# A change to a kernel

A Trainium2 kernel in Tile for eight cores. Each change is traced through the code before it is run; then its result is given, and at the end why.

## The inputs

From the reference program:

~~~python
kernel_name = 'mk_vit_tower_postln_d1_tok_img256_r4_0890c2'
~~~

The reference program's inputs, by name, type and shape, before any split over the cores:

~~~text
x: bfloat16 [128, 64, 64, 64]
L0_tok_ln_q_w: bfloat16 [64]
L0_tok_ln_q_b: bfloat16 [64]
L0_tok_Wq: bfloat16 [64, 64]
L0_tok_ln_kv_w: bfloat16 [64]
L0_tok_ln_kv_b: bfloat16 [64]
L0_tok_Wkv: bfloat16 [128, 64]
L0_tok_proj_w: bfloat16 [64, 64]
L0_tok_proj_b: bfloat16 [64]
L0_attn_w_qkv: bfloat16 [64, 192]
L0_attn_w_proj: bfloat16 [64, 64]
L0_attn_b_proj: bfloat16 [64]
L0_attn_slopes: bfloat16 [8]
L0_ffn_router_w: bfloat16 [8, 64]
L0_ffn_w1: bfloat16 [8, 64, 64]
L0_ffn_b1: bfloat16 [8, 64]
L0_ffn_w2: bfloat16 [8, 64, 64]
L0_ffn_b2: bfloat16 [8, 64]
~~~

## The kernel

This version passes the check below. Lines that stand in the diff are not repeated here, as marked.

~~~python
import concourse.bass as bass
import concourse.tile as tile
from concourse import mybir
F32 = mybir.dt.float32
BF = mybir.dt.bfloat16
AF = mybir.ActivationFunctionType
OP = mybir.AluOpType
AX = mybir.AxisListType
NPAIR = 8
EPS = 1e-5
def input_shard_spec():
    return {"x": (("core_a", "core_b", "hbm"), None, None, None)}
def kernel(tc, ins, outs):
    nc = tc.nc
    V, S, G, T, SY = nc.vector, nc.scalar, nc.gpsimd, nc.tensor, nc.sync
    x = ins["x"]
    out = outs[0]
    from contextlib import ExitStack
    with ExitStack() as es:
        cst = es.enter_context(tc.tile_pool(name="cst", bufs=1))
        xp = es.enter_context(tc.tile_pool(name="xp", bufs=4))
# ... lines 22 to 35 stand in the diff
        G.memset(idf[:], 0.0)
        G.affine_select(out=idf[:], in_=idf[:], compare_op=OP.not_equal, fill=1.0, base=0,
                        pattern=[[-1, 128]], channel_multiplier=1)
        idb = C([128, 128], BF, "idb")
        V.tensor_copy(idb[:], idf[:])
        onesbd = C([128, 128], BF, "onesbd")
        G.memset(onesbd[:], 0.0)
        G.memset(onesbd[0:64, 0:64], 1.0 / 64)
        G.memset(onesbd[64:128, 64:128], 1.0 / 64)
        cbd = C([128, 128], F32, "cbd")
        V.tensor_sub(cbd[:], idf[:], onesbd[:])
        cbd_b = C([128, 128], BF, "cbd_b")
        V.tensor_copy(cbd_b[:], cbd[:])
        cbd2_b = C([128, 128], BF, "cbd2_b")
        V.tensor_scalar_mul(cbd2_b[:], cbd[:], 2.0)
        poolw = C([128, 128], BF, "poolw")
        V.tensor_scalar_mul(poolw[:], idf[:], 1.0 / 16)
        cdup = C([64, 128], F32, "cdup")
        V.tensor_copy(cdup[:, 0:64], cbd[0:64, 0:64])
        V.tensor_copy(cdup[:, 64:128], cbd[0:64, 0:64])
        hm16 = C([128, 16], F32, "hm16")
        G.memset(hm16[:], 1.0)
        G.affine_select(out=hm16[:], in_=hm16[:], compare_op=OP.is_ge, fill=0.0, base=0,
                        pattern=[[-8, 16]], channel_multiplier=1)
        G.affine_select(out=hm16[:], in_=hm16[:], compare_op=OP.is_ge, fill=0.0, base=7,
                        pattern=[[8, 16]], channel_multiplier=-1)
        hm8 = C([128, 8], F32, "hm8")
        V.tensor_add(hm8[:], hm16[:, 0:8], hm16[:, 8:16])
        hsw = C([128, 2, 32], BF, "hsw")
        G.memset(hsw[:], 0.0)
        stw = C([128, 2, 32], BF, "stw")
        G.memset(stw[:], 0.0)
        for hf in range(2):
            V.tensor_copy(hsw[:, hf, 16 * hf:16 * hf + 16], hm16[:])
            G.memset(stw[0:64, hf, 16 * hf:16 * hf + 8], 1.0 / 64)
            G.memset(stw[64:128, hf, 16 * hf + 8:16 * hf + 16], 1.0 / 64)
        hbd = C([128, 128], F32, "hbd")
        V.tensor_copy(hbd[:].rearrange("p (a d) -> p a d", d=8), hm16[:].unsqueeze(2).to_broadcast([128, 16, 8]))
        def load(ap, shape, name, eng=None):
            t = C(shape, BF, name)
            (eng or S).dma_start(out=t[:], in_=ap)
            return t
        names = ["L0_tok_ln_q_w", "L0_tok_ln_q_b", "L0_tok_ln_kv_w", "L0_tok_ln_kv_b", "L0_tok_proj_b", "L0_attn_b_proj"]
        vecs = C([128, 6], BF, "vecs")
        b1raw = C([128, 4], BF, "b1raw")
        with nc.allow_non_contiguous_dma(reason="tiny vectors"):
            for i, nm in enumerate(names):
                for d in range(2):
                    S.dma_start(out=vecs[64 * d:64 * d + 64, i:i + 1], in_=ins[nm].rearrange("(p o) -> p o", o=1))
            S.dma_start(out=b1raw[:], in_=ins["L0_ffn_b1"].rearrange("(a b) f -> (b f) a", b=2))
        vf = C([128, 6], F32, "vf")
        V.tensor_copy(vf[:], vecs[:])
        b1 = C([128, 4], F32, "b1")
        V.tensor_copy(b1[:], b1raw[:])
        lnqw, lnqb, lnkw, lnkb, projb, bproj = [vf[:, i:i + 1] for i in range(6)]
        wkv = load(ins["L0_tok_Wkv"][:, :], [128, 64], "wkv")
        wq = load(ins["L0_tok_Wq"][:, :], [64, 64], "wq")
        prj = load(ins["L0_tok_proj_w"][:, :], [64, 64], "prj")
        wqkv = load(ins["L0_attn_w_qkv"][:, :], [64, 192], "wqkv")
        wpj = load(ins["L0_attn_w_proj"][:, :], [64, 64], "wpj")
        rw = load(ins["L0_ffn_router_w"][:, :], [8, 64], "rw")
        w1r = C([128, 8, 64], BF, "w1r")
        for d in range(2):
            S.dma_start(out=w1r[64 * d:64 * d + 64, :, :], in_=ins["L0_ffn_w1"].rearrange("e c f -> c e f"))
        w2r = C([128, 4, 64], BF, "w2r")
        S.dma_start(out=w2r[:], in_=ins["L0_ffn_w2"].rearrange("(a b) f c -> (b f) a c", b=2))
        b2r = load(ins["L0_ffn_b2"][:, :], [8, 64], "b2r")
        slop = C([128, 8], BF, "slop")
        S.dma_start(out=slop[:], in_=ins["L0_attn_slopes"].rearrange("(o h) -> o h", o=1).to_broadcast([128, 8]))
        nsl = C([128, 8], F32, "nsl")
        V.tensor_scalar_mul(nsl[:], slop[:], -1.0)
        def transpose_sb(src, rows, cols, name, dup=1):
            p = psA.tile([128, 128], BF, name="a", tag="a")
            T.transpose(p[0:cols, 0:rows], src, idb[0:rows, 0:rows])
            t = C([cols, dup * rows], F32, name)
            for d in range(dup):
                V.tensor_copy(t[:, d * rows:(d + 1) * rows], p[0:cols, 0:rows])
            return t
        def blockdiag(dst, ps, c0):
            G.memset(dst, 0.0)
            V.tensor_copy(dst[0:64, 0:64], ps[0:64, c0:c0 + 64])
            V.tensor_copy(dst[64:128, 64:128], ps[64:128, c0:c0 + 64])
        wkvT = transpose_sb(wkv[:], 128, 64, "wkvT")
        wkvTs = C([64, 128], F32, "wkvTs")
        V.tensor_scalar_mul(wkvTs[:], wkvT[:], lnkw[0:64])
        p = pa()
        T.matmul(p[:, 0:128], lhsT=cdup[:], rhs=wkvTs[:], start=True, stop=True)
        wk_bd = C([128, 128], BF, "wk_bd")
        blockdiag(wk_bd[:], p, 0)
        wv_bd = C([128, 128], BF, "wv_bd")
        G.memset(wv_bd[:], 0.0)
        wvv = wv_bd[:].rearrange("p (d i h) -> p i h d", i=2, h=8)
        for d in range(2):
            V.tensor_copy(wvv[64 * d:64 * d + 64, d, :, :], p[64 * d:64 * d + 64, 64:128].rearrange("p (h d) -> p h d", d=8))
        wqT = transpose_sb(wq[:], 64, 64, "wqT", dup=2)
        wqTs = C([64, 64], F32, "wqTs")
        V.tensor_scalar(wqTs[:], wqT[:, 0:64], lnqw[0:64], 0.125, op0=OP.mult, op1=OP.mult)
        p = pa()
        T.matmul(p[:, 0:64], lhsT=cdup[:], rhs=wqTs[:], start=True, stop=True)
        wq_bd = C([128, 128], BF, "wq_bd")
        blockdiag(wq_bd[:], p, 0)
        p = pa()
        T.matmul(p[:, 0:1], lhsT=wqT[:], rhs=lnqb[0:64], start=True, stop=True)
        bq = C([128, 1], F32, "bq")
        V.tensor_scalar_mul(bq[:], p[:, 0:1], 0.125)
        prjT = transpose_sb(prj[:], 64, 64, "prjT", dup=2)
        perm = C([64, 128], F32, "perm")
        V.tensor_copy(perm[:].rearrange("p (d i h) -> p i h d", i=2, h=8),
                      idf[0:64, 0:64].rearrange("p (h d) -> p h d", d=8).unsqueeze(1).to_broadcast([64, 2, 8, 8]))
        imk = C([128, 2], F32, "imk")
        for d in range(2):
            V.tensor_reduce(out=imk[:, d:d + 1], in_=hm16[:].rearrange("p (a i) -> p i a", i=2)[:, d, :], axis=AX.X, op=OP.add)
        prj_bd = C([128, 128], BF, "prj_bd")
        p = pa()
        idup = C([64, 128], F32, "idup")
        V.tensor_copy(idup[:, 0:64], idf[0:64, 0:64])
        V.tensor_copy(idup[:, 64:128], idf[0:64, 0:64])
        T.matmul(p[:, 0:64], lhsT=perm[:], rhs=prjT[:, 0:64], start=True, stop=True)
        for d in range(2):
            V.tensor_scalar_mul(prj_bd[:, 64 * d:64 * d + 64], p[:, 0:64], imk[:, d:d + 1])
        p = pa()
        wvTd = C([64, 128], F32, "wvTd")
        V.tensor_copy(wvTd[:, 0:64], wkvT[:, 64:128])
        V.tensor_copy(wvTd[:, 64:128], wkvT[:, 64:128])
        T.matmul(p[:, 0:1], lhsT=wvTd[:], rhs=lnkb[0:64], start=True, stop=True)
        bv = C([128, 1], F32, "bv")
        V.tensor_copy(bv[:], p[:, 0:1])
        p = pa()
        T.matmul(p[:, 0:1], lhsT=prjT[:], rhs=bv[0:64], start=True, stop=True)
        cprj = C([128, 1], F32, "cprj")
        V.tensor_add(cprj[:], p[:, 0:1], projb)
        wf = C([64, 192], F32, "wf")
        V.tensor_copy(wf[:], wqkv[:])
        lq_bd = C([128, 128], BF, "lq_bd")
        lk_bd = C([128, 128], BF, "lk_bd")
        lkv_bd = C([128, 256], BF, "lkv_bd")
        p = pa()
        T.matmul(p[:, 0:192], lhsT=idup[:], rhs=wf[:], start=True, stop=True)
        blockdiag(lq_bd[:], p, 0)
        blockdiag(lk_bd[:], p, 64)
        V.tensor_copy(lkv_bd[:, 0:128], lk_bd[:])
        blockdiag(lkv_bd[:, 128:256], p, 128)
        lqh = C([128, 8, 128], BF, "lqh")
        hcol = C([128, 8, 128], BF, "hcol")
        G.memset(hcol[:], 1.0)
# ... lines 181 to 187 stand in the diff
        wpc = C([128, 64], F32, "wpc")
        V.tensor_copy(wpc[:], p[:, 0:64])
        wpc_bd = C([128, 128], BF, "wpc_bd")
# ... lines 191 to 203 stand in the diff
        G.iota(jm[64:128], pattern=[[0, 1]], base=0, channel_multiplier=1, allow_small_or_imprecise_dtypes=True)
        irow = C([128, 64], F32, "irow")
        G.iota(irow[:], pattern=[[1, 64]], base=0, channel_multiplier=0, allow_small_or_imprecise_dtypes=True)
        dif = C([128, 64], F32, "dif")
        V.tensor_scalar(dif[:], irow[:], jm[:], 0.0, op0=OP.subtract, op1=OP.max)
        lm = C([128, 8, 64], F32, "lm")
        for h in range(8):
            S.activation(lm[:, h, :], dif[:], AF.Exp, scale=nsl[:, h:h + 1])
        V.tensor_scalar_mul(lm[:], lm[:], SC)
        for d in range(2):
            G.affine_select(out=lm[64 * d:64 * d + 64], in_=lm[64 * d:64 * d + 64], compare_op=OP.is_ge, fill=0.0, base=0,
                            pattern=[[0, 8], [1, 64]], channel_multiplier=-1)
        nslp = C([128, 1], F32, "nslp")
        ntmp = C([128, 8], F32, "ntmp")
        V.tensor_mul(ntmp[:], nsl[:], hm8[:])
        V.tensor_reduce(out=nslp[:], in_=ntmp[:], axis=AX.X, op=OP.add)
        qdt = C([128, 64], F32, "qdt")
        S.activation(qdt[:], irow[:], AF.Exp, scale=nslp[:])
        V.tensor_scalar_mul(qdt[:], qdt[:], SC)
        icol = C([128, 4], F32, "icol")
        for k, b0 in enumerate((64, 128, 192, 64)):
            G.iota(icol[:, k:k + 1], pattern=[[0, 1]], base=b0, channel_multiplier=-1, allow_small_or_imprecise_dtypes=True)
        V.tensor_scalar_max(icol[:], icol[:], 0.0)
        kdt = C([128, 4, 8], F32, "kdt")
        for k in range(4):
            S.activation(kdt[:, k, :], nsl[:], AF.Exp, scale=icol[:, k:k + 1])
        G.memset(kdt[64:128, 0, :], 0.0)
        G.memset(kdt[64:128, 3, :], 0.0)
        kdf = C([128, 4, 16, 8], F32, "kdf")
        for d in range(2):
            V.tensor_copy(kdf[:, :, 8 * d:8 * d + 8, :], kdt[:].unsqueeze(3).to_broadcast([128, 4, 8, 8]))
        w1p = C([128, 2, 4, 128], BF, "w1p")
        G.memset(w1p[:], 0.0)
        for d in range(2):
            V.tensor_copy(w1p[64 * d:64 * d + 64, d, :, :], w1r[64 * d:64 * d + 64].rearrange("p (a b) f -> p a (b f)", b=2))
        w2c = C([128, 4, 64], BF, "w2c")
        for a in range(4):
            p = psA.tile([128, 128], BF, name="a", tag="a")
            T.transpose(p[0:64, :], w2r[:, a, :], idb[:])
            w2T = C([64, 128], F32, "w2T%d" % a)
            V.tensor_copy(w2T[:], p[0:64, :])
            p2 = pa()
            T.matmul(p2[:, 0:64], lhsT=w2T[:], rhs=cdup[:, 0:64], start=True, stop=True)
            V.tensor_copy(w2c[:, a, :], p2[:, 0:64])
        rwT = transpose_sb(rw[:], 8, 64, "rwT")
        p = pa()
        T.matmul(p[:, 0:8], lhsT=idup[:], rhs=rwT[:], start=True, stop=True)
        rw_bd = C([128, 16], BF, "rw_bd")
        G.memset(rw_bd[:], 0.0)
        V.tensor_copy(rw_bd[0:64, 0:8], p[0:64, 0:8])
        V.tensor_copy(rw_bd[64:128, 8:16], p[64:128, 0:8])
        b2T = transpose_sb(b2r[:], 8, 64, "b2T")
        b2Td = C([64, 2, 16], F32, "b2Td")
        V.memset(b2Td[:], 0.0)
        V.tensor_copy(b2Td[:, 0, 0:8], b2T[:])
        V.tensor_copy(b2Td[:, 1, 8:16], b2T[:])
        b2c = C([16, 2, 64], BF, "b2c")
        for d in range(2):
            p = pa()
            T.matmul(p[0:16, 0:64], lhsT=b2Td[:, d, :], rhs=cdup[:, 0:64], start=True, stop=True)
            V.tensor_copy(b2c[:, d, :], p[0:16, 0:64])
# ... lines 265 to 304 stand in the diff
            qrs = wk.tile([128, 256], F32, name="qrs", bufs=1)
            rsqrt(qrs[:], qvp[:, 0:256], qrs[:])
            qn = wk.tile([128, 256], F32, name="qn", bufs=1)
# ... lines 308 to 355 stand in the diff
            G.tensor_mul(aw[:], er[:], rs[:].unsqueeze(1).to_broadcast([128, 16, 32]))
            awd = dr.tile([128, 512], BF, name="awd")
# ... lines 358 to 376 stand in the diff
            hf = wk.tile([128, 256], F32, name="hf", bufs=1)
            V.tensor_add(hf[:], h_ps[:, 0:256], pool_f[:])
            hhi = wk.tile([128, 256], BF, name="hhi")
# ... lines 380 to 386 stand in the diff
            lk = wk.tile([128, 256], BF, name="lk")
# ... lines 388 to 394 stand in the diff
            vtk = wk.tile([128, 2, 128], BF, name="vtk")
            S.copy(vtk[:], kv_ps[:].rearrange("p (c k) -> p c k", c=2)[:, :, 128:256])
            kdc = wk.tile([128, 4, 128], BF, name="kdc")
# ... lines 398 to 438 stand in the diff
                                 rhs=qbd[r0:r0 + 64, :, b0:b0 + 64], start=True, stop=True)
                    pm = ch.tile([128, 8, 64], BF, name="pm")
# ... lines 441 to 474 stand in the diff
            lg = wk.tile([128, 8, 8], F32, name="lg")
            V.tensor_copy(lg[:].rearrange("p a b -> p (a b)"), lg_ps[:, 0:64])
            m8 = wk.tile([128, 8, 8], F32, name="m8")
            for a in range(8):
                V.max(out=m8[:, a, :], in_=lg[:, a, :])
            sel = wk.tile([128, 8, 8], F32, name="sel")
# ... lines 481 to 487 stand in the diff
            V.tensor_reduce(out=z[:], in_=le[:], axis=AX.X, op=OP.add)
            lt = wk.tile([128, 8, 8], F32, name="lt")
            V.tensor_mul(lt[:], le[:], sel[:])
            den = wk.tile([128, 8], F32, name="den")
            V.tensor_reduce(out=den[:], in_=lt[:], axis=AX.X, op=OP.add)
            V.scalar_tensor_tensor(den[:], in0=z[:], scalar=1e-12, in1=den[:], op0=OP.mult, op1=OP.max)
            V.reciprocal(den[:], den[:])
# ... lines 495 to 501 stand in the diff
            ctd = dr.tile([16, 512], BF, name="ctd")
            SY.dma_start(out=ctd[:], in_=ct[:].rearrange("p k q -> p (k q)"))
            cb = wk.tile([128, 4, 2, 512], BF, name="cb", bufs=1)
            srcv = ctd[:].rearrange("(i a b) n -> b a i n", i=2, a=4)
# ... lines 506 to 584 stand in the diff
~~~

## The check

Each version is built for the chip and then run in the instruction-level simulator with its race detector on. The run must end, and the outputs must be finite and agree with the reference within bounds. A version can fail by a data race, a semaphore race, a deadlock, NaN or inf, wrong values, a read of memory that it has not written, or a refusal by the build. The simulator fills memory that was never written with NaN and refuses most reads of bytes that still belong to an earlier tile. Tile gives a tile its slot at its first write; tiles of one tag take their slots in the order in which the code first writes them, while other ready work may be reordered; a deadlock over slots is found when the kernel is built.

## Change 1, to the kernel above

~~~diff
--- before.py
+++ after.py
@@ -22,14 +22,16 @@
         wk = es.enter_context(tc.tile_pool(name="wk", bufs=2))
         ch = es.enter_context(tc.tile_pool(name="ch", bufs=4))
         dr = es.enter_context(tc.tile_pool(name="dr", bufs=2, space=bass.MemoryType.DRAM))
-        psA = es.enter_context(tc.tile_pool(name="psA", bufs=3, space=bass.MemoryType.PSUM))
-        psB = es.enter_context(tc.tile_pool(name="psB", bufs=2, space=bass.MemoryType.PSUM))
-        psH = es.enter_context(tc.tile_pool(name="psH", bufs=1, space=bass.MemoryType.PSUM))
+        psA = es.enter_context(tc.tile_pool(name="psA", bufs=2, space=bass.MemoryType.PSUM))
+        psD = es.enter_context(tc.tile_pool(name="psD", bufs=2, space=bass.MemoryType.PSUM))
+        psS = es.enter_context(tc.tile_pool(name="psS", bufs=1, space=bass.MemoryType.PSUM))
+        psL = es.enter_context(tc.tile_pool(name="psL", bufs=1, space=bass.MemoryType.PSUM))
         psY = es.enter_context(tc.tile_pool(name="psY", bufs=1, space=bass.MemoryType.PSUM))
+        psO = es.enter_context(tc.tile_pool(name="psO", bufs=1, space=bass.MemoryType.PSUM))
         def pa(name="a", dt=F32, n=512):
             return psA.tile([128, n], dt, name=name, tag="a")
-        def pb(name="b"):
-            return psB.tile([128, 512], F32, name=name, tag="b")
+        def pd(name="d"):
+            return psD.tile([128, 512], F32, name=name, tag="d")
         def C(shape, dt, name):
             return cst.tile(shape, dt, name=name)
         idf = C([128, 128], F32, "idf")
@@ -181,7 +183,6 @@
         for pat, bs, in (([[-1, 8], [0, 2], [1, 8], [0, 8]], 0),):
             G.affine_select(out=hcol[:], in_=hcol[:], compare_op=OP.is_equal, fill=0.0, base=bs, pattern=pat, channel_multiplier=0)
         V.tensor_mul(lqh[:], lq_bd[:].unsqueeze(1).to_broadcast([128, 8, 128]), hcol[:])
-        wvT = transpose_sb(wqkv[:, 128:192], 64, 64, "lwvT", dup=2)
         wpjT = transpose_sb(wpj[:], 64, 64, "wpjT", dup=2)
         p = pa()
         T.matmul(p[:, 0:64], lhsT=wpjT[:], rhs=cdup[:, 0:64], start=True, stop=True)
@@ -191,13 +192,6 @@
         G.memset(wpc_bd[:], 0.0)
         for d in range(2):
             V.tensor_copy(wpc_bd[64 * d:64 * d + 64, 64 * d:64 * d + 64], wpc[64 * d:64 * d + 64, :])
-        wpm = C([64, 8, 64], F32, "wpm")
-        for h in range(8):
-            V.tensor_scalar_mul(wpm[:, h, :], wpc[0:64, :], hm8[0:64, h:h + 1])
-        p = pa()
-        T.matmul(p[:], lhsT=wvT[:], rhs=wpm[:].rearrange("p a b -> p (a b)"), start=True, stop=True)
-        mp = C([128, 512], BF, "mp")
-        V.tensor_copy(mp[:], p[:])
         SC = 8.0 ** -0.5
         jm = C([128, 1], F32, "jm")
         G.iota(jm[0:64], pattern=[[0, 1]], base=0, channel_multiplier=1, allow_small_or_imprecise_dtypes=True)
@@ -265,40 +259,69 @@
         epsc = C([128, 1], F32, "epsc")
         V.memset(epsc[:], EPS)
         LNEXP = "natural_log_exp_and_others"
-        xts, sqs, abcs, hps, h2s, cbs = {}, {}, {}, {}, {}, {}
+        st = {}
         def rsqrt(out_, in_, tmp, scale=1.0):
             S.activation(tmp, in_, AF.Ln, bias=epsc[:], scale=scale)
             S.activation(out_, tmp, AF.Exp, scale=-0.5)
         def XV(t):
             return t[:].rearrange("p (ph i pw j) -> p i j ph pw", ph=16, i=4, pw=16, j=4)
+        def load_x(pr):
+            xt = xp.tile([128, 4096], BF, name="xt", tag="xt")
+            sq = xp.tile([128, 4096], BF, name="sq", tag="sq", bufs=2)
+            src = x[2 * pr:2 * pr + 2].rearrange("b c h w -> (b c) (h w)")
+            np_ = 4 if pr == 0 else 1
+            for k in range(np_):
+                w = 4096 // np_
+                SY.dma_start(out=xt[:, w * k:w * k + w], in_=src[:, w * k:w * k + w])
+            st[pr] = dict(xt=xt, sq=sq)
         def gL(pr):
-            xt = xp.tile([128, 4096], BF, name="xt", tag="xt", bufs=3)
-            SY.dma_start(out=xt[:], in_=x[2 * pr:2 * pr + 2].rearrange("b c h w -> (b c) (h w)"))
-            sq = xp.tile([128, 4096], BF, name="sq", tag="sq", bufs=2)
-            xts[pr], sqs[pr] = xt, sq
+            yield 0.0
+            load_x(pr)
             for k in range(4):
+                yield 0.3 + 0.1 * k
                 sl = slice(1024 * k, 1024 * k + 1024)
-                G.tensor_mul(sq[:, sl], xt[:, sl], xt[:, sl])
-                yield
-        def chunkmm(dst, lhsT, src, j, first=True, last=True):
+                xt, sq = st[pr]["xt"], st[pr]["sq"]
+                (V if pr == 0 and k % 2 else G).tensor_mul(sq[:, sl], xt[:, sl], xt[:, sl])
+        def chunkmm(dst, lhsT, src, j):
             for i in range(4):
                 T.matmul(dst[:, i * 128:(i + 1) * 128], lhsT=lhsT, rhs=src[:, i, :, 2 * j:2 * j + 2, :],
-                         start=(first and i == 0), stop=(last and i == 3), skip_group_check=True)
-        def gA(pr):
-            xv, sv = XV(xts[pr]), XV(sqs[pr])
+                         start=(i == 0), stop=(i == 3), skip_group_check=True)
+        def gA1(pr):
+            yield 0.05
+            d = st[pr]
+            xv, sv = XV(d["xt"]), XV(d["sq"])
             pl = pa("pl")
             for n in range(16):
                 T.matmul(pl[:, 0:256], lhsT=poolw[:], rhs=xv[:, n // 4, n % 4, :, :], start=(n == 0), stop=(n == 15), skip_group_check=True)
-            pool_f = wk.tile([128, 256], F32, name="pool_f")
-            S.activation(pool_f[:], pl[:, 0:256], AF.Identity, bias=cprj[:])
             pool_b = wk.tile([128, 256], BF, name="pool_b")
             S.copy(pool_b[:], pl[:, 0:256])
-            hps[pr] = pool_f
-            yield
+            pool_f = wk.tile([128, 256], F32, name="pool_f", bufs=3)
+            S.activation(pool_f[:], pl[:, 0:256], AF.Identity, bias=cprj[:])
+            d["pool_f"] = pool_f
+            yield 0.15
             qst = pa("qst")
             T.matmul(qst[:, 0:256], lhsT=cbd_b[:], rhs=pool_b[:], start=True, stop=True)
             qsq = wk.tile([128, 256], BF, name="qsq")
             S.activation(qsq[:], qst[:, 0:256], AF.Square)
+            def stat(src, name):
+                dst = pa(name)
+                for hf in range(2):
+                    for i in range(4):
+                        for g in range(4):
+                            j = 4 * hf + g
+                            T.matmul(dst[32 * g:32 * g + 32, i * 128:(i + 1) * 128],
+                                     lhsT=stw[:, hf, :], rhs=src[:, i, :, 2 * j:2 * j + 2, :],
+                                     start=(hf == 0 and i == 0), stop=(hf == 1 and i == 3), skip_group_check=True)
+                return dst
+            yield 0.25
+            mean_ps = stat(xv, "mean")
+            msq = wk.tile([128, 512], F32, name="msq", bufs=1)
+            S.activation(msq[:], mean_ps[:], AF.Square)
+            yield 0.45
+            ex2_ps = stat(sv, "ex2")
+            var = wk.tile([128, 512], F32, name="var", bufs=1)
+            V.tensor_sub(var[:], ex2_ps[:], msq[:])
+            yield 0.66
             qvp = pa("qvp")
             T.matmul(qvp[:, 0:256], lhsT=onesbd[:], rhs=qsq[:], start=True, stop=True)
             T.matmul(qvp[:, 256:512], lhsT=wq_bd[:], rhs=pool_b[:], start=True, stop=True)
@@ -308,48 +331,39 @@
             V.tensor_mul(qn[:], qvp[:, 256:512], qrs[:])
             qb = wk.tile([128, 256], BF, name="qb")
             V.tensor_scalar_add(qb[:], qn[:], bq[:])
-            yield
-            mean_ps = pb("mean")
-            ex2_ps = pb("ex2")
-            for (dst, src, w) in ((mean_ps, xv, stw), (ex2_ps, sv, stw)):
-                for hf in range(2):
-                    for i in range(4):
-                        for g in range(4):
-                            j = 4 * hf + g
-                            T.matmul(dst[32 * g:32 * g + 32, i * 128:(i + 1) * 128],
-                                     lhsT=w[:, hf, :], rhs=src[:, i, :, 2 * j:2 * j + 2, :],
-                                     start=(hf == 0 and i == 0), stop=(hf == 1 and i == 3), skip_group_check=True)
-                yield
-            msq = wk.tile([128, 512], F32, name="msq", bufs=1)
-            S.activation(msq[:], mean_ps[:], AF.Square)
-            var = wk.tile([128, 512], F32, name="var")
-            V.tensor_sub(var[:], ex2_ps[:], msq[:])
+            d["qb"] = qb
+            yield 0.7
             rst = wk.tile([128, 512], F32, name="rst")
             rsqrt(rst[:], var[:], var[:])
-            yield
-            s_ps = pb("s")
+            d["rst"] = rst
+        def gA2(pr):
+            d = st[pr]
+            xv, qb, rst = XV(d["xt"]), d["qb"], d["rst"]
+            s_ps = psS.tile([128, 512], F32, name="s", tag="s")
             for j in range(8):
-                kp = pa("kp")
+                yield 0.02 + 0.05 * j
+                kp = pd("kp")
                 chunkmm(kp, wk_bd[:], xv, j)
                 pkq = ch.tile([128, 16, 32], BF, name="pkq")
                 V.tensor_mul(pkq[:], kp[:].rearrange("p (n q) -> p n q", n=16),
                              qb[:, 32 * j:32 * j + 32].unsqueeze(1).to_broadcast([128, 16, 32]))
                 T.matmul(s_ps[32 * (j % 4):32 * (j % 4) + 32, :], lhsT=hsw[:, j // 4, :],
                          rhs=pkq[:].rearrange("p n q -> p (n q)"), start=(j // 4 == 0), stop=(j // 4 == 1), skip_group_check=True)
-                yield
+            yield 0.45
             ss = wk.tile([128, 16, 32], BF, name="ss")
             V.tensor_mul(ss[:].rearrange("p n q -> p (n q)"), s_ps[:], rst[:])
             mx = wk.tile([128, 32], BF, name="mx")
             V.tensor_reduce(out=mx[:], in_=ss[:].rearrange("p n q -> p q n"), axis=AX.X, op=OP.max)
             sd = wk.tile([128, 16, 32], BF, name="sd")
             V.tensor_sub(sd[:], ss[:], mx[:].unsqueeze(1).to_broadcast([128, 16, 32]))
-            yield
+            yield 0.6
             ee = wk.tile([128, 16, 32], BF, name="ee")
             S.activation(ee[:], sd[:], AF.Exp)
-            sm = wk.tile([128, 32], F32, name="sm")
-            V.tensor_reduce(out=sm[:], in_=ee[:].rearrange("p n q -> p q n"), axis=AX.X, op=OP.add)
+            sm = pd("sm")
+            for n in range(16):
+                T.matmul(sm[:, 0:32], lhsT=idb[:], rhs=ee[:, n, :], start=(n == 0), stop=(n == 15), skip_group_check=True)
             rs = wk.tile([128, 32], F32, name="rs")
-            V.reciprocal(rs[:], sm[:])
+            V.reciprocal(rs[:], sm[:, 0:32])
             er = wk.tile([128, 16, 32], F32, name="er", bufs=1)
             G.tensor_mul(er[:].rearrange("p n q -> p (n q)"), ee[:].rearrange("p n q -> p (n q)"), rst[:])
             aw = wk.tile([128, 16, 32], BF, name="aw")
@@ -358,19 +372,20 @@
             SY.dma_start(out=awd[:], in_=aw[:].rearrange("p n q -> p (n q)"))
             abc = wk.tile([128, 8, 512], BF, name="abc")
             src = awd[:].rearrange("(a i) t -> i a t", i=16)
-            for d in range(8):
-                SY.dma_start(out=abc[16 * d:16 * d + 16, :, :], in_=src)
-            abcs[pr] = abc
-            yield
-        def gB(pr):
-            xv, abc, pool_f = XV(xts[pr]), abcs[pr], hps[pr]
-            h_ps = psH.tile([128, 512], F32, name="h", tag="h")
+            for k in range(8):
+                SY.dma_start(out=abc[16 * k:16 * k + 16, :, :], in_=src)
+            d["abc"] = abc
+        def gB1(pr):
+            d = st[pr]
+            xv, abc, pool_f = XV(d["xt"]), d["abc"], d["pool_f"]
             av = wk.tile([128, 8, 16, 32], BF, name="av", bufs=1)
             for j in range(8):
-                vp = pa("vp")
+                yield 0.04 + 0.05 * j
+                vp = pd("vp")
                 chunkmm(vp, wv_bd[:], xv, j)
                 V.tensor_mul(av[:, j, :, :].rearrange("p n q -> p (n q)"), vp[:], abc[:, (j % 4) * 2 + j // 4, :])
-                yield
+            yield 0.45
+            h_ps = pd("h")
             for n in range(16):
                 T.matmul(h_ps[:, 0:256].rearrange("p (j q) -> p j q", j=8), lhsT=prj_bd[:], rhs=av[:, :, n, :], start=(n == 0),
                          stop=(n == 15), skip_group_check=True)
@@ -380,7 +395,7 @@
             S.copy(hhi[:], hf[:])
             hlo = wk.tile([128, 256], BF, name="hlo")
             V.scalar_tensor_tensor(hlo[:], in0=hf[:], scalar=bproj, in1=hhi[:], op0=OP.add, op1=OP.subtract)
-            yield
+            yield 0.55
             qk_ps = pa("qk")
             T.matmul(qk_ps[:, 0:256], lhsT=lq_bd[:], rhs=hhi[:], start=True, stop=True)
             T.matmul(qk_ps[:, 256:512], lhsT=lk_bd[:], rhs=hhi[:], start=True, stop=True)
@@ -388,7 +403,7 @@
             S.copy(lk[:], qk_ps[:, 256:512])
             qdc = wk.tile([128, 3, 64], BF, name="qdc")
             V.tensor_mul(qdc[:], qk_ps[:, 64:256].rearrange("p (b i) -> p b i", b=3), qdt[:].unsqueeze(1).to_broadcast([128, 3, 64]))
-            yield
+            yield 0.6
             kv_ps = pa("kvp")
             for c in range(2):
                 T.matmul(kv_ps[:, 256 * c:256 * c + 256], lhsT=hhi[:, 128 * c:128 * c + 128], rhs=lkv_bd[:], start=True, stop=True)
@@ -398,41 +413,29 @@
             V.tensor_mul(kdc[:, 0:3, :], kv_ps[:, 0:128].unsqueeze(1).to_broadcast([128, 3, 128]),
                          kdf[:, 0:3].rearrange("p k a d -> p k (a d)"))
             V.tensor_mul(kdc[:, 3, :], kv_ps[:, 256:384], kdf[:, 3].rearrange("p a d -> p (a d)"))
-            yield
-            st_ps = pa("st")
+            qbd = wk.tile([128, 8, 256], BF, name="qbd")
+            for hg in range(4):
+                yield 0.62 + 0.06 * hg
+                qp = pa("qp")
+                for k in range(2):
+                    T.matmul(qp[:, 256 * k:256 * k + 256], lhsT=lqh[:, 2 * hg + k, :], rhs=hhi[:], start=True, stop=True)
+                S.copy(qbd[:, 2 * hg:2 * hg + 2, :].rearrange("p a b -> p (a b)"), qp[:])
+            yield 0.85
+            st_ps = pd("st")
             T.matmul(st_ps[:, 0:384], lhsT=vtk[:, 0, :], rhs=kdc[:, 0:3, :].rearrange("p a b -> p (a b)"), start=True, stop=False, skip_group_check=True)
             T.matmul(st_ps[:, 256:384], lhsT=vtk[:, 1, :], rhs=kdc[:, 3, :], start=False, stop=True, skip_group_check=True)
             stm = wk.tile([128, 3, 128], BF, name="stm")
             V.tensor_mul(stm[:], st_ps[:, 0:384].rearrange("p (b k) -> p b k", b=3), hbd[:].unsqueeze(1).to_broadcast([128, 3, 128]))
-            sp_ps = pa("sp")
-            for b in range(3):
-                T.matmul(sp_ps[:, 128 * b:128 * b + 128], lhsT=stm[:, b, :], rhs=wpc_bd[:], start=True, stop=True)
-            spb = wk.tile([128, 3, 128], BF, name="spb")
-            S.copy(spb[:].rearrange("p a b -> p (a b)"), sp_ps[:, 0:384])
-            yield
-            qbd = wk.tile([128, 8, 256], BF, name="qbd", bufs=1)
-            for hg in range(4):
-                qp = pa("qp")
-                for k in range(2):
-                    T.matmul(qp[:, 256 * k:256 * k + 256], lhsT=lqh[:, 2 * hg + k, :], rhs=hhi[:], start=True, stop=True)
-                S.copy(qbd[:, 2 * hg:2 * hg + 2, :].rearrange("p a b -> p (a b)"), qp[:])
-                yield
-            y = psY.tile([128, 2, 512], F32, name="y", tag="y")
-            for par in range(2):
-                for k, src in enumerate((hhi, hlo)):
-                    T.matmul(y[:, par, 0:128].rearrange("p (b i) -> p b i", b=2), lhsT=cbd_b[:],
-                             rhs=src[:].rearrange("p (b e i) -> p e b i", b=2, e=2)[:, par, :, :], start=(k == 0), stop=False, skip_group_check=True)
-            for b in range(1, 4):
-                T.matmul(y[:, b % 2, 64 * (b // 2):64 * (b // 2) + 64], lhsT=spb[:, b - 1, :], rhs=qdc[:, b - 1, :],
-                         start=False, stop=False, skip_group_check=True)
+            d.update(hhi=hhi, hlo=hlo, lk=lk, qdc=qdc, vtk=vtk, qbd=qbd, stm=stm)
+        def gB2(pr):
+            d = st[pr]
+            hhi, hlo, lk, qdc, vtk, qbd, stm = [d[k] for k in ("hhi", "hlo", "lk", "qdc", "vtk", "qbd", "stm")]
+            o_ps = psL.tile([128, 512], F32, name="lo", tag="lo")
             for c in range(2):
                 for im in range(2):
+                    yield 0.03 + 0.1 * (2 * c + im)
                     r0 = 64 * im
-                    vq_ps = pa("vq")
-                    T.matmul(vq_ps[:], lhsT=hhi[r0:r0 + 64, 128 * c:128 * c + 128], rhs=mp[r0:r0 + 64, :], start=True, stop=True)
-                    vq = ch.tile([128, 512], BF, name="vq")
-                    S.copy(vq[:], vq_ps[:])
-                    sc_ps = pa("sc")
+                    sc_ps = pd("sc")
                     for e in range(2):
                         b0 = 128 * c + 64 * e
                         T.matmul(sc_ps[64 * e:64 * e + 64, :], lhsT=lk[r0:r0 + 64, b0:b0 + 64],
@@ -441,34 +444,49 @@
                     V.tensor_mul(pm[:].rearrange("p a b -> p (a b)"), sc_ps[:], lm[:].rearrange("p a b -> p (a b)"))
                     for h in range(8):
                         for e in range(2):
-                            T.matmul(y[r0:r0 + 64, e, 64 * c:64 * c + 64], lhsT=vq[64 * e:64 * e + 64, 64 * h:64 * h + 64],
-                                     rhs=pm[64 * e:64 * e + 64, h, :], start=False, stop=(h == 7 and c == 1), skip_group_check=True)
-                    yield
-            yc = y[:, :, 0:128]
-            ysq = wk.tile([128, 2, 128], BF, name="ysq")
-            S.activation(ysq[:], yc, AF.Square)
+                            c0 = 128 * c + 64 * im + 8 * h
+                            T.matmul(o_ps[64 * e:64 * e + 64, c0:c0 + 8], lhsT=pm[64 * e:64 * e + 64, h, :],
+                                     rhs=vtk[64 * e:64 * e + 64, c, 64 * im + 8 * h:64 * im + 8 * h + 8],
+                                     start=True, stop=True, skip_group_check=True)
+            yield 0.42
+            ob = wk.tile([128, 2, 128], BF, name="ob")
+            S.copy(ob[:].rearrange("p a b -> p (a b)"), o_ps[:, 0:256])
+            oT = pa("oT")
+            for c in range(2):
+                T.matmul(oT[:, 128 * c:128 * c + 128], lhsT=ob[:, c, :], rhs=idb[:], start=(c == 0), stop=False, skip_group_check=True)
+            for b in range(1, 4):
+                T.matmul(oT[:, 64 * b:64 * b + 64], lhsT=stm[:, b - 1, :], rhs=qdc[:, b - 1, :],
+                         start=False, stop=(b == 3), skip_group_check=True)
+            oTb = wk.tile([128, 256], BF, name="oTb")
+            S.copy(oTb[:], oT[:, 0:256])
+            yield 0.5
+            y = psY.tile([128, 512], F32, name="y", tag="y")
+            for k, src in enumerate((hhi, hlo)):
+                T.matmul(y[:, 0:256], lhsT=cbd_b[:], rhs=src[:], start=(k == 0), stop=False, skip_group_check=True)
+            T.matmul(y[:, 0:256], lhsT=wpc_bd[:], rhs=oTb[:], start=False, stop=True, skip_group_check=True)
+            ysq = wk.tile([128, 256], BF, name="ysq")
+            S.activation(ysq[:], y[:, 0:256], AF.Square)
+            yield 0.72
             yv = pa("yv")
-            T.matmul(yv[:, 0:256], lhsT=onesbd[:], rhs=ysq[:].rearrange("p a b -> p (a b)"), start=True, stop=True)
-            yrs = wk.tile([128, 2, 128], F32, name="yrs")
-            rsqrt(yrs[:].rearrange("p a b -> p (a b)"), yv[:, 0:256], yrs[:].rearrange("p a b -> p (a b)"))
-            yield
-            h2 = wk.tile([128, 2, 2, 64], F32, name="h2", bufs=1)
-            V.tensor_mul(h2[:].rearrange("p b e i -> p e b i"), yc.rearrange("p e (b i) -> p e b i", b=2),
-                         yrs[:].rearrange("p e (b i) -> p e b i", b=2))
-            h2f = h2[:].rearrange("p b e i -> p (b e i)")
+            T.matmul(yv[:, 0:256], lhsT=onesbd[:], rhs=ysq[:], start=True, stop=True)
+            yrs = wk.tile([128, 256], F32, name="yrs")
+            rsqrt(yrs[:], yv[:, 0:256], yrs[:])
+            yield 0.78
+            h2 = wk.tile([128, 256], F32, name="h2", bufs=1)
+            V.tensor_mul(h2[:], y[:, 0:256], yrs[:])
             h2h = wk.tile([128, 256], BF, name="h2h", bufs=4)
-            S.copy(h2h[:], h2f)
+            S.copy(h2h[:], h2[:])
             h2l = wk.tile([128, 256], BF, name="h2l", bufs=4)
-            V.tensor_sub(h2l[:], h2f, h2h[:])
-            h2s[pr] = (h2h, h2l)
-            yield
+            V.tensor_sub(h2l[:], h2[:], h2h[:])
+            d["h2"] = (h2h, h2l)
         def TQ(t):
             return t[:].rearrange("p (q t) -> p t q", t=2)
         def gR(u):
-            lg_ps = pa("lg")
+            yield 0.0
+            lg_ps = pd("lg")
             for k2 in range(2):
                 for t in range(2):
-                    for k, src in enumerate(h2s[2 * u + k2]):
+                    for k, src in enumerate(st[2 * u + k2]["h2"]):
                         c0 = 32 * k2 + 16 * t
                         T.matmul(lg_ps[:, c0:c0 + 16], lhsT=TQ(src)[:, t, :], rhs=rw_bd[:],
                                  start=(c0 == 0 and k == 0), stop=(k2 == 1 and t == 1 and k == 1), skip_group_check=True)
@@ -481,7 +499,6 @@
             V.tensor_tensor(sel[:], lg[:], m8[:, :, 1:2].to_broadcast([128, 8, 8]), op=OP.is_ge)
             ld = wk.tile([128, 8, 8], F32, name="ld")
             V.tensor_sub(ld[:], lg[:], m8[:, :, 0:1].to_broadcast([128, 8, 8]))
-            yield
             le = wk.tile([128, 8, 8], F32, name="le")
             S.activation(le[:], ld[:], AF.Exp)
             z = wk.tile([128, 8], F32, name="z")
@@ -495,7 +512,7 @@
             cw = wk.tile([128, 8, 8], BF, name="cw")
             V.tensor_mul(cw[:], lt[:], den[:].unsqueeze(2).to_broadcast([128, 8, 8]))
             ct = wk.tile([16, 4, 128], BF, name="ct")
-            cp = psA.tile([128, 4, 128], BF, name="cp", tag="a")
+            cp = psD.tile([128, 4, 128], BF, name="cp", tag="d")
             for k in range(4):
                 T.transpose(cp[0:16, k, :], cw[:].rearrange("p (k i) e -> p k (i e)", k=4)[:, k, :], idb[:])
             V.tensor_copy(ct[:], cp[0:16])
@@ -506,79 +523,82 @@
             for e2 in range(2):
                 for im in range(2):
                     SY.dma_start(out=cb[64 * e2:64 * e2 + 64, :, im, :], in_=srcv[e2, :, im, :].unsqueeze(0).to_broadcast([64, 4, 512]))
-            cbs[u] = (ct, cb)
-            yield
-        def gC(u):
-            ct, cb = cbs[u]
-            o = psY.tile([128, 2, 512], F32, name="o", tag="y")
-            for k2 in range(2):
-                h2h, h2l = h2s[2 * u + k2]
-                for t in range(2):
-                    ob = o[:, k2, 128 * t:128 * t + 128]
-                    for k, src in enumerate((h2h, h2l)):
-                        T.matmul(ob, lhsT=TQ(src)[:, t, :], rhs=cbd2_b[:], start=(t == 0 and k == 0), stop=False, skip_group_check=True)
-                    T.matmul(ob, lhsT=ct[:, 2 * k2 + t, :], rhs=b2c[:].rearrange("p a b -> p (a b)"), start=False, stop=False, skip_group_check=True)
+            st["c%d" % u] = (ct, cb, wk.tile([128, 4, 128], BF, name="mine"))
+        def gC(pr):
+            u, k2 = pr // 2, pr % 2
+            yield 0.14
+            ct, cb, mine = st["c%d" % u]
+            h2h, h2l = st[pr]["h2"]
             S.preload_act_table(AF.Gelu)
+            o = psO.tile([128, 512], F32, name="o", tag="o")
+            for t in range(2):
+                ob = o[:, 128 * t:128 * t + 128]
+                for k, src in enumerate((h2h, h2l)):
+                    T.matmul(ob, lhsT=TQ(src)[:, t, :], rhs=cbd2_b[:], start=(t == 0 and k == 0), stop=False, skip_group_check=True)
+                T.matmul(ob, lhsT=ct[:, 2 * k2 + t, :], rhs=b2c[:].rearrange("p a b -> p (a b)"), start=False, stop=False, skip_group_check=True)
             for a in range(4):
-                for k2 in range(2):
-                    h2h, h2l = h2s[2 * u + k2]
-                    hp = pa("hp")
-                    for im in range(2):
-                        T.matmul(hp[:, 256 * im:256 * im + 256], lhsT=w1p[:, im, a, :], rhs=TQ(h2h), start=True, stop=True)
-                    ge = ch.tile([128, 2, 256], BF, name="ge")
-                    S.activation(ge[:].rearrange("p a b -> p (a b)"), hp[:], AF.Gelu, bias=b1[:, a:a + 1])
-                    gc = ch.tile([128, 2, 2, 128], BF, name="gc")
-                    (V if u == 3 else G).tensor_mul(gc[:].rearrange("p i t q -> p i (t q)"), ge[:], cb[:, a, :, 256 * k2:256 * k2 + 256])
-                    for im in range(2):
-                        for t in range(2):
-                            T.matmul(o[:, k2, 128 * t + 64 * im:128 * t + 64 * im + 64], lhsT=gc[:, im, t, :], rhs=w2c[:, a, :],
-                                     start=False, stop=(a == 3), skip_group_check=True)
-                yield
+                yield 0.2 + 0.08 * a
+                hp = pa("hp")
+                for im in range(2):
+                    T.matmul(hp[:, 256 * im:256 * im + 256], lhsT=w1p[:, im, a, :], rhs=TQ(h2h), start=True, stop=True)
+                ge = ch.tile([128, 2, 256], BF, name="ge")
+                S.activation(ge[:].rearrange("p a b -> p (a b)"), hp[:], AF.Gelu, bias=b1[:, a:a + 1])
+                gc = ch.tile([128, 2, 2, 128], BF, name="gc")
+                (V if pr >= 6 else G).tensor_mul(gc[:].rearrange("p i t q -> p i (t q)"), ge[:], cb[:, a, :, 256 * k2:256 * k2 + 256])
+                for im in range(2):
+                    for t in range(2):
+                        T.matmul(o[:, 128 * t + 64 * im:128 * t + 64 * im + 64], lhsT=gc[:, im, t, :], rhs=w2c[:, a, :],
+                                 start=False, stop=(a == 3), skip_group_check=True)
+            yield 0.5
             S.preload_act_table_set(LNEXP)
-            osq = wk.tile([128, 2, 256], F32, name="osq", bufs=1)
-            S.activation(osq[:], o[:, :, 0:256], AF.Square)
-            ov = wk.tile([128, 8], F32, name="ov")
-            V.tensor_reduce(out=ov[:], in_=osq[:].rearrange("p k (g c) -> p (k g) c", c=64), axis=AX.X, op=OP.add)
+            yield 0.62
+            osq = wk.tile([128, 256], F32, name="osq", bufs=1)
+            S.activation(osq[:], o[:, 0:256], AF.Square)
+            ov = wk.tile([128, 4], F32, name="ov")
+            V.tensor_reduce(out=ov[:], in_=osq[:].rearrange("p (g c) -> p g c", c=64), axis=AX.X, op=OP.add)
+            yield 0.75
             rsqrt(ov[:], ov[:], ov[:], scale=1.0 / 64)
-            mine = wk.tile([128, 4, 128], BF, name="mine")
-            for k2 in range(2):
-                V.tensor_mul(mine[:, 2 * k2:2 * k2 + 2, :].rearrange("p i (t c) -> p t i c", t=2),
-                             o[:, k2, 0:256].rearrange("p (t i c) -> p t i c", t=2, i=2),
-                             ov[:, 4 * k2:4 * k2 + 4].rearrange("p (t i) -> p t i", t=2).unsqueeze(3).to_broadcast([128, 2, 2, 64]))
-            yield
-            every = wk.tile([128, 8, 4, 128], BF, name="every")
-            with tc.collective(replica_groups=[list(range(8))], shared_outs=[every[:]], sems=1) as cc:
-                (recv,) = cc.sems
-                cc.remote_dma_broadcast_einops(every[:].rearrange("p r a b -> p r (a b)"), mine[:].rearrange("p a b -> p (a b)"),
-                                               remote_sem=recv, repeat="R p f -> S p R f")
-                cc.wait_inc(recv, 16, acquire=[every[:]])
-            ovw = out.rearrange("(r s i) (p t) c -> s r p i (t c)", r=8, s=4, t=2)
-            for r in range(8):
-                (SY if r % 2 or u < 3 else S).dma_start(out=ovw[u, r], in_=every[:, r, :, :])
-            yield
-        def seq(*gs):
-            for g in gs:
-                yield from g
+            V.tensor_mul(mine[:, 2 * k2:2 * k2 + 2, :].rearrange("p i (t c) -> p t i c", t=2),
+                         o[:, 0:256].rearrange("p (t i c) -> p t i c", t=2, i=2),
+                         ov[:].rearrange("p (t i) -> p t i", t=2).unsqueeze(3).to_broadcast([128, 2, 2, 64]))
+            if k2 == 1:
+                yield 0.95
+                every = wk.tile([128, 8, 4, 128], BF, name="every", bufs=1)
+                with tc.collective(replica_groups=[list(range(8))], shared_outs=[every[:]], sems=1) as cc:
+                    (recv,) = cc.sems
+                    cc.remote_dma_broadcast_einops(every[:].rearrange("p r a b -> p r (a b)"), mine[:].rearrange("p a b -> p (a b)"),
+                                                   remote_sem=recv, repeat="R p f -> S p R f")
+                    cc.wait_inc(recv, 16, acquire=[every[:]])
+                ovw = out.rearrange("(r s i) (p t) c -> s r p i (t c)", r=8, s=4, t=2)
+                for r in range(8):
+                    (SY if r % 2 or u < 3 else S).dma_start(out=ovw[u, r], in_=every[:, r, :, :])
         def merge(*gs):
-            gs = list(gs)
-            while gs:
-                for g in list(gs):
-                    try:
-                        next(g)
-                    except StopIteration:
-                        gs.remove(g)
+            live = []
+            for k, g in enumerate(gs):
+                live.append([next(g), k, g])
+            while live:
+                e = min(live)
+                try:
+                    e[0] = next(e[2])
+                except StopIteration:
+                    live.remove(e)
         with tc.manual_schedule(engines={mybir.EngineType.Activation}):
             S.preload_act_table_set(LNEXP)
-            merge(gL(0))
-            for t in range(NPAIR + 1):
+            merge(gL(0), gA1(0))
+            for t in range(12):
                 gs = []
+                if t >= 4 and t % 2 == 0:
+                    gs.append(gR((t - 4) // 2))
+                if t + 1 < NPAIR:
+                    gs += [gL(t + 1)]
+                if 1 <= t and t - 1 < NPAIR:
+                    gs.append(gB1(t - 1))
+                if 2 <= t and t - 2 < NPAIR:
+                    gs.append(gB2(t - 2))
                 if t < NPAIR:
-                    gs.append(gA(t))
+                    gs.append(gA2(t))
+                if 4 <= t:
+                    gs.append(gC(t - 4))
                 if t + 1 < NPAIR:
-                    gs.append(gL(t + 1))
-                if t >= 1:
-                    gs.append(gB(t - 1))
-                if t >= 3 and t % 2 == 1:
-                    gs.append(seq(gR((t - 3) // 2), gC((t - 3) // 2)))
+                    gs += [gA1(t + 1)]
                 merge(*gs)
-            merge(seq(gR(3), gC(3)))
~~~

### Trace

1. Hunks in order.
 - Pools: psA goes from 3 to 2 slots. psB and psH go; psD (2), psS, psL and psO (1 each) arrive; `pb` becomes `pd`.
 - Weights: `wvT`, `wpm` and `mp` are removed.
 - `gL`/`load_x`: `xt` takes the pool's 4 slots; `sq` keeps 2 and is written in four 1024-column slices at times 0.3 + 0.1k.
 - `gA` is split into `gA1` (pool, mean, ex2, qvp, rst) and `gA2` (scores, softmax, abc); `sm` becomes 16 matmuls.
 - `gB` is split into `gB1` and `gB2`; local attention writes `o_ps`, then `oT`, then `y` in one bank.
 - `gR` uses tag "d" and allocates `mine`; `gC` works per pair; `every` has one slot.
 - `merge` becomes a time-ordered queue; the driver runs 12 steps.

2. PSUM space. psA 2 + psD 2 + psS 1 + psL 1 + psY 1 + psO 1 = 8 banks. `y` is now `[128, 512]` F32, 2 KiB, which is one bank. The total is exactly the 8 banks there are.

3. SBUF growth per partition. `xt` adds 8 KiB, `qbd` 4 KiB, `pool_f` 1 KiB; `every` drops 8 KiB, `vq` 4 KiB, `wpm` 2 KiB, `mp` 1 KiB. The net of these is a drop of 2 KiB.

4. How `merge` orders code. `live.append([next(g), k, g])` runs each generator to its first yield. Then `e = min(live)` resumes the entry with the smallest time, ties going to the smaller k. Code standing after `yield v` is therefore emitted at time v. k is unique, so generators are never compared.

5. Does `gA1(0)` find its input in `merge(gL(0), gA1(0))`? The entries are gL 0.0 and gA1 0.05. gL resumes first: `load_x(pr)` sets `st[0]` and issues the DMAs, then the loop yields 0.3. gA1 at 0.05 reads `d["xt"]`, whose four DMA pieces cover all 4096 columns. `pl`, `pool_b` and `pool_f` are written there.

6. Are all four slices of `sq` written before `ex2`? The queue continues thus:
 - 0.15 gA1: `qst`, `qsq`; yields 0.25.
 - 0.25 gA1: `stat(xv, "mean")`, `msq`; yields 0.45.
 - 0.3 gL: k=0, slice 0:1024 of `sq`; yields 0.4.
 - 0.4 gL: k=1, slice 1024:2048, on V for pair 0; yields 0.5.
 - Now gA1 holds 0.45 and gL 0.5, so gA1 is the minimum: `ex2_ps = stat(sv, "ex2")` is emitted.
 - 0.5 gL: slice 2048:3072. 0.6 gL: slice 3072:4096.
 The read of `sq` precedes two of its writes in the code.

7. Does `stat` really touch the late columns? `XV` splits 4096 as ph 16, i 4, pw 16, j 4, so one ph is 256 columns. `src[:, i, :, 2 * j:2 * j + 2, :]` with j = 4*hf + g takes ph 2j and 2j+1.
 - hf=0, g=0: ph 0 and 1, columns 0 to 511, written.
 - hf=0, g=3: ph 6 and 7, columns up to 2047, written.
 - hf=1, g=0: j=4, ph 8 and 9, columns 2048 to 2559, not yet written.
 - hf=1, g=3: ph 14 and 15, columns up to 4095, not yet written.
 Every hf=1 matmul, sixteen of thirty-two, reads columns that no earlier instruction writes.

8. Can the scheduler put the writes first? Tile derives RAW and WAR from the order in which accesses are traced. The read is traced before the multiplications of k=2 and k=3, so those two become writes that wait on the read (WAR). Reordering of ready work cannot turn the edge round. `manual_schedule` names Activation only, and neither side of this edge is on Activation.

9. What are those bytes for pair 0? `sq` has its own tag and slots in xp, and `sq(0)` is its first tile, so nothing has stored there. The simulator holds NaN in them. The moving operand of the hf=1 matmuls is NaN, `ex2_ps` is accumulated from it, and `var`, `rst`, `ss` and `er` follow. For pair 2, the third tile on two slots, the same columns hold bytes of `sq(0)`. All later pairs have the same order, because step t lists both `gL(t + 1)` and `gA1(t + 1)` with these times.

10. Slot deadlock, as the build would meet it sooner. Is any tile kept past the code point where its slot is wanted again?
 - `pl`, `qst`, `mean`, `ex2`, `qvp`, `kp`, `vp`, `sc`, `h`, `st`, `sm`, `lg`, `cp` are each consumed in the segment that writes them.
 - `s_ps` lives over yields but alone in psS; likewise `o_ps` in psL, `y` in psY, `o` in psO, one generator each per step.
 - `hhi`, `lk`, `qdc`, `stm`, `qbd` are written in step p+1 and last read in step p+2; the tile two later is written in step p+3.
 - `pool_f` (3 slots): written p-1, read p+1, reused p+2. `h2h` (4): written p+2, last read p+4, reused p+6.
 None wants a slot before its last reader in code order.

11. PSUM flags of the new groups. In `o_ps` every matmul has `start=True, stop=True` and its own 8 columns on its 64 partitions. The Trainium skill's PSUM page says `first_mm` clears bits and leaves data, so earlier columns stay. `oT` starts once at c=0; c=1 finds clear bits and overwrites, and the `stm` products then add. `y` starts at k=0 over all 256 columns. These sums hold.

12. `st["c%d" % u]` for an even pair: gR sits at 0.0 with k=0 and runs whole before gC at 0.14. Both `h2` entries come from steps 2u+2 and 2u+3, before 2u+4. No stale name there.

13. Weighing. Slots, banks and accumulation give no refusal or cycle in the printed lines. The first fault is certain on every schedule: `ex2` at 0.45 reads `sq` columns 2048 to 4095, whose writers stand at 0.5 and 0.6. On pair 0 these bytes were never written, and NaN in the statistics is the consequence. The forecast is a failure by a read of unwritten memory, with NaN on the way as the nearest alternative name for it.

Verdict before the run: it reads memory that it has not written, or goes out of bounds (chance of passing: 3 in 100).

### Result

The version read memory that it had not written, or went out of bounds.

~~~text
concourse.bass_interp.WorkerFailure: Worker process crashed during simulation: 1 (exit code 1), 2 (exit code 1), 3 (exit code 1), 4 (exit code 1), 5 (exit code 1), 6 (exit code 1), 7 (exit code 1), 8 (exit code 1)
Worker 1 raised RuntimeError: Attempt to read data for sbuf tensor sq_411 (id: 82) accessed memory that's uninitialized
(The other workers' errors are in this exception's `raised`, and on stderr.)
~~~

## Trying a fix

Steps 6 to 9 found it: `sq_411` is the `sq` that the `ex2` matmuls read before slices 2 and 3 are multiplied. The writes must precede 0.45. Separately, unchanged `st_ps` holds [v, k], but `oT` now contracts it directly with `qdc`; that needs [k, v], mended too.

~~~diff
--- before.py
+++ after.py
@@ -279,5 +279,5 @@
             load_x(pr)
             for k in range(4):
-                yield 0.3 + 0.1 * k
+                yield 0.1 + 0.1 * k
                 sl = slice(1024 * k, 1024 * k + 1024)
                 xt, sq = st[pr]["xt"], st[pr]["sq"]
@@ -423,6 +423,7 @@
             yield 0.85
             st_ps = pd("st")
-            T.matmul(st_ps[:, 0:384], lhsT=vtk[:, 0, :], rhs=kdc[:, 0:3, :].rearrange("p a b -> p (a b)"), start=True, stop=False, skip_group_check=True)
-            T.matmul(st_ps[:, 256:384], lhsT=vtk[:, 1, :], rhs=kdc[:, 3, :], start=False, stop=True, skip_group_check=True)
+            for b in range(3):
+                T.matmul(st_ps[:, 128 * b:128 * b + 128], lhsT=kdc[:, b, :], rhs=vtk[:, 0, :], start=(b == 0), stop=False, skip_group_check=True)
+            T.matmul(st_ps[:, 256:384], lhsT=kdc[:, 3, :], rhs=vtk[:, 1, :], start=False, stop=True, skip_group_check=True)
             stm = wk.tile([128, 3, 128], BF, name="stm")
             V.tensor_mul(stm[:], st_ps[:, 0:384].rearrange("p (b k) -> p b k", b=3), hbd[:].unsqueeze(1).to_broadcast([128, 3, 128]))
~~~

The four `sq` slices now stand at 0.1, 0.2, 0.3 and 0.4, all before `ex2` at 0.45, in every step. The state gets one start per bank; blocks 1 and 2 find clear bits and overwrite, and the last product adds to block 2. `hbd` is symmetric, so the mask holds. No tile or bank is added. The single slot of `every` and the new rounding of `ob` and `oTb` remain as risks. Chance of passing: 82 in 100.

The patched version passed the check.

The run confirms the two hunks together, and the patched version was not run on a chip. No run tried either hunk alone, so the need for the `st_ps` hunk rests on the code. The patch cures both faults and gives up the later places of the four squarings in the code. Moving the `ex2` segment from `yield 0.45` past 0.6 would also order them.

## Why change 1 failed

Tile builds dependencies in the order in which accesses are traced, so a multiplication emitted after the read can only wait behind it. Before the change `merge(gL(0))` ran alone, and each `gL(t + 1)` ended one step before `gA(t + 1)`.

The second rule is that of the matmul, `lhsT.T @ rhs`: both operands carry the summed index on partitions. The product with `wpc_bd` used to turn `stm` into `spb`, with k channels on partitions, before `qdc` met it. Without that product, `stm` must reach the matmul as [k, v], and the patch gets this by building `st_ps` so.

A chip would be harmed by the first fault (not run): the variance would use leftover SBUF bytes, or an earlier pair's squares, with no error raised.

The trace in hindsight. The forecast was right. Step 6 decided it, by placing the `ex2` read at 0.45 between writes at 0.4 and 0.5; step 7 confirmed that sixteen of thirty-two matmuls touch the late columns.

Step 11 is right about the flags, but its close, "These sums hold.", is false of the values. The `oT` products sum v channels of `stm` against q channels of `qdc`. Shapes stay 128 by 128, so nothing refuses it. By the code wrong values follow; no run showed them, since the first failure came earlier and the patched version mends both places.

Step 9 carries NaN on through `ex2_ps` to `er`; by the message the simulator refused the read itself, so no NaN travelled on. Step 13 errs in the same way where it calls NaN in the statistics the consequence.

The results settle that build and slots raised no earlier failure, and that the patched version's values agree with the reference within the bounds.

To carry over. When generators are interleaved by time keys, list every writer's key against the reader's key, and check that all slices of a tile are emitted before the first read that spans them. When an intermediate matmul is dropped, recheck which index of its input lies on partitions.
